# A change to a kernel

A Trainium2 kernel in raw Bass. Each change is traced through the code before it is run; then its result is given, and at the end why.

## The inputs

From the reference program:

~~~python
kernel_name = 'mk_conv_seq_d4_conv_nchw512_r2_6983b7'
~~~

The reference program's inputs, by name, type and shape:

~~~text
x: float32 [8, 256, 32, 32]
L0_conv_w_proj: float32 [256, 768]
L0_conv_b_proj: float32 [768]
L0_conv_w_out: float32 [256, 256]
L0_conv_b_out: float32 [256]
L1_conv_gn_w: float32 [256]
L1_conv_gn_b: float32 [256]
L1_conv_wq: float32 [256, 256]
L1_conv_bq: float32 [256]
L1_conv_wk: float32 [256, 256]
L1_conv_bk: float32 [256]
L1_conv_wv: float32 [256, 256]
L1_conv_bv: float32 [256]
L1_conv_wo: float32 [256, 256]
L1_conv_bo: float32 [256]
L2_conv_f_w: float32 [256, 256]
L2_conv_f_b: float32 [256]
L2_conv_g_w: float32 [256, 256]
L2_conv_g_b: float32 [256]
L2_conv_h_w: float32 [256, 256]
L2_conv_h_b: float32 [256]
L2_conv_o_w: float32 [256, 256]
L2_conv_o_b: float32 [256]
L3_conv_w_qk: float32 [256, 256]
L3_conv_b_qk: float32 [256]
L3_conv_w_v: float32 [256, 256]
L3_conv_b_v: float32 [256]
L3_conv_mix_weight: float32 [2, 32]
L3_conv_w_out: float32 [256, 256]
L3_conv_bn_weight: float32 [256]
L3_conv_bn_bias: float32 [256]
~~~

## The kernel

This version passes the check below. Parts that the changes do not touch are left out, as marked.

~~~python
from contextlib import ExitStack
import concourse.bass as bass
from concourse import mybir
F32 = mybir.dt.float32
F32R = mybir.dt.float32r
ALU = mybir.AluOpType
ACT = mybir.ActivationFunctionType
X = mybir.AxisListType.X
P = 128
B = 8
C = 256
N = 1024
CT = C // P
NT = N // P
# ... lines 15 to 24 left out
UNITS = [(g, half) for g in range(NG) for half in range(2)]
# ... lines 26 to 28 left out
SLOTS = 3
WIN = 16
POOLED = 16
N2 = POOLED * POOLED
# ... lines 33 to 61 left out
def tensor_steps():
    s = []
    for u in UNITS:
# ... lines 65 to 70 left out
        s += [("pv0", *u, NT - 1), ("m0", *next_unit(*u)), ("den0", *u)] if next_unit(*u) else (
# ... lines 72 to 78 stand in the diff
        s += [("m", layer), ("st", layer, 0), ("st", layer, 1)]
        for n in range(2, NT):
            s += [("st", layer, n), ("pv", layer, n - 2)]
# ... lines 82 to 91 stand in the diff
    s = []
# ... lines 93 to 97 left out
            s += [("res_hi", *last_unit(*u))] if last_unit(*u) and jt == 2 else []
# ... lines 99 to 117 stand in the diff
    for u in UNITS:
        last, following = last_unit(*u), next_unit(*u)
# ... lines 120 to 132 left out
    for layer in (1, 2):
# ... lines 134 to 145 left out
        for n in range(NT - 1):
            s += [("rec", layer, 0)] if n == 5 else []
# ... lines 148 to 154 stand in the diff
        s += [("stat", 2, 1, ct) for ct in range(CT)] if layer == 1 else []
# ... lines 156 to 167 stand in the diff
def pool_steps():
    s = []
    for u in UNITS:
        s += [("rows0", *last_unit(*u))] if last_unit(*u) else []
# ... lines 172 to 178 stand in the diff
    if kind in ("s0", "max0"):
# ... lines 180 to 186 stand in the diff
        self.names, self.count, self.place = names, len(names), {n: k + 1 for k, n in enumerate(names)}
        self.head = {n for n in names if of_head(n)}
    def at(self, batch, *name):
        return (batch + (name not in self.head)) * self.count + self.place[name]
    def in_turn(self, turn, *name):
        return (turn + 1) * self.count + self.place[name]
    def start(self, head=True, body=True):
        self.todo = list(self.names)
        self.made = [n for n in self.names if (head if n in self.head else body)]
    def one(self, *name):
        assert self.made.pop(0) == name, name
        steps = self.todo.index(name) + 1
        del self.todo[:steps]
        return steps
def last_readers(name):
    kind, rest = name[0], name[1:]
# ... lines 203 to 209 stand in the diff
        "gn": ("vector", "offset", 1),
# ... lines 211 to 217 stand in the diff
                    L2_h_b, L2_o_w, L2_o_b, L3_w_qk, L3_b_qk, L3_w_v, L3_b_v, L3_mix, L3_w_out,
                    L3_bn_w, L3_bn_b, out):
    tensor, scalar, vector, gps = (Steps(f()) for f in (tensor_steps, scalar_steps, vector_steps, pool_steps))
    tiles = [n for n in tensor.names if not n[0].startswith("pv")]
    place = {n: k for k, n in enumerate(tiles)}
    home, rings = {}, {"whole": 0, "rows": 0, "scores": 0}
    for n in tiles:
        kind, unit, looped = n[0], n[1:3], False
        if kind in ("st0", "den0"):
# ... lines 227 to 229 left out
        elif kind == "m0":
# ... lines 231 to 238 stand in the diff
            home[n] = ((2, 0), (3, 1 - n[2]), (2, 1))[rings[ring] % 3]
# ... lines 240 to 263 left out
    x_v = x.rearrange("b (t p) h w -> b p t (h w)", p=P)
# ... lines 265 to 269 left out
    with ExitStack() as ctx:
# ... lines 271 to 274 left out
        def share(*uses):
            made = {}
            for use in uses[:-1]:
                with ExitStack() as short:
                    for name, shape, dt in use:
                        made[name] = short.enter_context(nc.sbuf_tensor(name, shape, dt))
            for name, shape, dt in uses[-1]:
                made[name] = sb(name, shape, dt)
            return made
# ... lines 284 to 307 left out
        max_in = sb("max_in", [P, N], F32R)
# ... lines 309 to 324 stand in the diff
                       [("qk_r", [P, CT, 2, 2, N], F32R)])
        stage, p0, qk_r, fin_qk = (shared[n] for n in ("stage", "p0", "qk_r", "fin_qk"))
        shared = share([("vh", [P, NT, C], F32R), ("vl", [P, NT, C], F32R), ("ph", [P, 2, N], F32R),
# ... lines 328 to 343 stand in the diff
        pv = ctx.enter_context(nc.psum_tensor("pv", [P, N], F32))
        def where(*name):
            k, half = home[name]
            t = (*tile, pv)[k]
            return t[:] if half is None else t[:, half * HALF:(half + 1) * HALF]
        names = ["bq0", "bk0", "bv0", "bo0", "gnw", "gnb", "bq1", "bk1", "bv1", "bo1", "bq2", "bk2",
                 "bv2", "bo2", "b3", "bnw", "bnb", "bvo0", "bvo1", "bvo2", "scale", "shift", "bnscale", "bnshift"]
        def col(name, ct=None):
            k = 2 * names.index(name)
            return cols[:, k:k + 2] if ct is None else cols[:, k + ct:k + ct + 1]
# ... lines 354 to 360 left out
        kbar, larger, mix_sum, mix_rec, mix_pi = (pairs[:, 22 + 2 * k:24 + 2 * k] for k in range(5))
        logits, mix_e, logits_in = pairs[:, 32:36], pairs[:, 36:40], pairs[:, 40:44]
        win = sb("win", [P, NT * C // WIN])
        win_r = sb("win_r", [P, NT * C // WIN])
# ... lines 365 to 367 left out
        vector_done = sem("vector_done"); pool_done = sem("pool_done")
        w3_kept = sem("w3_kept"); w3_back = sem("w3_back")
        x_loaded = sem("x_loaded"); act_loaded = sem("act_loaded")
# ... lines 371 to 381 left out
        def _(sp):
# ... lines 383 to 406 left out
            def key_ones(g):
                sp.dma_start(stack[IMAX:K0, g, 1].rearrange("p h (a n) -> p (h a) n", n=P).bitcast(F32),
                             ones[0:NMAX, :].rearrange("p (a n) -> p a n", a=1)
                             .broadcast_to((NMAX, G * N // P, P))).then_inc(key_ones_in[g], 16)
            def stack_parts(g):
                parts = qk_r[:, g].rearrange("p t s n -> p (t s) n")
                for h in range(G):
                    for k, pair in enumerate((slice(0, 4, 2), slice(0, 4, 3), slice(1, 3))):
                        sp.dma_start(stack[D * k:D * k + D, g, :, h, :].bitcast(F32),
# ... lines 416 to 439 stand in the diff
                    sp.dma_start(z_dram[n], act[:]).then_inc(z_stored, 16)
                    sp.wait_ge(z_stored, 16 * n)
                sp.dma_start(act[:], x_v[n]).then_inc(act_loaded, 16)
# ... lines 443 to 455 left out
                    sp.wait_ge(tensor_done, tensor.at(B - 1, "smt", 1))
# ... lines 457 to 466 left out
        def _(pool):
# ... lines 468 to 485 left out
            for m, w in ((gn_avg, 8), (heads_mask, D)):
# ... lines 487 to 489 left out
                note(pe.affine_select(out=v, in_=v, compare_op=ALU.is_ge, fill=0.0, base=w - 1,
# ... lines 491 to 499 stand in the diff
                        pe.tensor_tensor(rows0[:], rec0[:].rearrange("p (a n) -> p a n", a=1).broadcast_to((P, HT, P)),
                                         seg_own[:].rearrange("p (t a) -> p t a", a=1).broadcast_to((P, HT, P)), ALU.mult
                                         ).then_inc(pool_done, gps.one("rows0", *last_unit(*u)))
# ... lines 503 to 527 left out
                for k in range(10):
# ... lines 529 to 537 left out
                    for ct in range(CT):
# ... lines 539 to 545 left out
                        pe.tensor_tensor(o, i0, i1, op).then_inc(pool_done, gps.one("pool", k, ct))
                pool.wait_ge(vector_done, vector.at(b, "win_rec", 0))
                w4 = NT * C // WIN // 2
# ... lines 549 to 555 stand in the diff
            ID = ACT.Identity
            def tile_wait(b, *name):
                act_e.wait_ge(tensor_done, tensor.at(b, *name))
                return where(*name)
# ... lines 560 to 587 left out
            sc.activation(b3_parts[:], b3row[:, 0:C], ID).then_inc(setup_scalar, 1)
            act_e.wait_ge(setup_tensor, 12)
            sc.activation(pairs[:, 46:47], ones[:, 0:1], ID).then_inc(scalar_ready, 1)
            def turn(b, first=False, last=False):
                scalar.start(not last, not first)
                def x_hi(k, ct):
# ... lines 594 to 607 stand in the diff
                        act_e.wait_ge(tensor_done, tensor.at(b, "den0", *u))
                    elif adder(*u, max(jt, 1), pair) == "pool":
                        act_e.wait_ge(pool_done, gps.at(b, "add0", *u, max(jt, 1), pair))
# ... lines 611 to 617 left out
                        act_e.wait_ge(tensor_done, tensor.at(b, "pv0", *former[0], former[1]))
# ... lines 619 to 629 left out
                    act_e.wait_ge(tensor_done, tensor.at(b, "pv0", g, half, NT - 1))
# ... lines 631 to 655 left out
                for layer in (1, 2) if not first else ():
# ... lines 657 to 664 left out
                    for t in range(2):
                        for ct in range(CT):
# ... lines 667 to 672 stand in the diff
                    def feat_hi(k):
                        dst = side[:, 0] if layer == 1 else xh
# ... lines 675 to 683 left out
                    def pv_out(half):
# ... lines 685 to 688 left out
                    scale = float(C) ** -0.5 if layer == 1 else 1.0
                    for n in range(NT):
# ... lines 691 to 696 left out
                        scores = tile_wait(b, "st", layer, n)
                        for name in ("exp_hi", "exp") if n < NT - 1 else ("exp", "exp_hi"):
                            dst = ph if name == "exp_hi" else p12
                            sc.activation(dst[:, n % 2, :], scores, ACT.Exp, scale=scale
# ... lines 701 to 707 stand in the diff
                        v_hi(2, 0)
                    feat_hi(1)
                def kt_exp(k):
# ... lines 711 to 719 stand in the diff
                        act_e.wait_ge(x3_stored, 16 * b + 16)
                        act_e.wait_ge(pool_done, gps.at(b, "pool", 9, CT - 1))
                        act_e.wait_ge(vector_done, vector.at(b, "stat", 3, 1, CT - 1))
                    sc.activation((zlast if last else act)[:, ct, :], z, ID
                                  ).then_inc(scalar_done, scalar.one("z_kept", ct))
                head, body = not last, not first
                if first:
# ... lines 727 to 732 stand in the diff
                    if body:
# ... lines 734 to 755 stand in the diff
            with act_e.Fori(0, B - 1) as b:
                turn(b)
            turn(B - 1, last=True)
            act_e.wait_ge(bn_steps, 3)
            sc.activation(y2, veps, ACT.Sqrt).then_inc(bn_steps, 1)
            act_e.wait_ge(bn_steps, 11)
            for b in FIN_ORDER:
# ... lines 763 to 765 left out
                for ct in range(CT):
                    sc.activation(z[:, ct, :], z[:, ct, :], ID, bias=col("bnshift", ct),
                                  scale=col("bnscale", ct)).then_inc(bn_scaled, 1)
        @block.vector
        def _(dve):
            ve = nc.vector
            TT, STT, TS = ve.tensor_tensor, ve.scalar_tensor_tensor, ve.tensor_scalar
# ... lines 773 to 814 left out
            def turn(b, first=False, last=False):
                vector.start(not last, not first)
                def own(*step):
                    dve.wait_ge(vector_done, vector.in_turn(b, *step))
                def batch_of(step):
                    return b + 1 if of_head(step) else b
                def tile_wait(*name):
                    dve.wait_ge(tensor_done, tensor.at(batch_of(name), *name))
                    return where(*name)
                def scalar_wait(*step):
                    dve.wait_ge(scalar_done, scalar.at(batch_of(step), *step))
# ... lines 826 to 832 stand in the diff
                    STT(qk_r[:, g, t, 1, :], tile[slot("qk0", t, g)][:], col(("bq0", "bk0")[t], g),
                        f(qk_r[:, g, t, 0, :]), ALU.add, ALU.subtract).then_inc(vector_done, vector.one("qk0_lo", t, g))
                def max0(g, h, it):
                    t = tile_wait("s0", g, h, it)
# ... lines 837 to 940 left out
                for layer in (1, 2) if not first else ():
# ... lines 942 to 949 left out
                        t = tile_wait("gn")
# ... lines 951 to 953 left out
                        dve.wait_ge(tensor_done, tensor.at(b, "pv_groups"))
# ... lines 955 to 1037 left out
                    for n in range(NT - 1):
# ... lines 1039 to 1045 left out
                        if n == 3:
# ... lines 1047 to 1053 stand in the diff
                    feat_lo(layer + 1, 0)
# ... lines 1055 to 1066 left out
                    t = tile_wait("kt", k)
                    w, wm = kw[:, k * W4:(k + 1) * W4, :], win[:, k * W4:(k + 1) * W4]
                    w_in = t.rearrange("p (w e) -> p w e", e=WIN)
                    ve.tensor_reduce(wm, w_in, X, ALU.max).then_inc(vector_done, vector.one("win_max", k))
                    own("win_max", k)
                    TT(w, w_in, wide(wm), ALU.subtract).then_inc(vector_done, vector.one("kt_sub", k))
                def windows(k):
                    w, ws = kw[:, k * W4:(k + 1) * W4, :], win[:, k * W4:(k + 1) * W4]
                    wr = win_r[:, k * W4:(k + 1) * W4]
                    scalar_wait("kt_exp", k)
                    ve.tensor_reduce(ws, w, X, ALU.add).then_inc(vector_done, vector.one("win_sum", k))
                    own("win_sum", k)
                    ve.reciprocal(wr, ws).then_inc(vector_done, vector.one("win_rec", k))
                def softmax(k):
# ... lines 1081 to 1094 stand in the diff
                        row = slice(2 * b + k, 2 * b + k + 1) if last else bass.ds(2 * b + k, 1)
                        ve.bn_stats(bn_rows[:, ct, row, :], (zlast if last else act)[:, ct, k * HALF:(k + 1) * HALF]
                                    ).then_inc(vector_done, vector.one("z_stat", ct, k))
                head, body = not last, not first
# ... lines 1099 to 1110 left out
                if head:
# ... lines 1112 to 1122 stand in the diff
                       heads_mask[:].rearrange("p (a n) -> p a n", a=1).broadcast_to((P, CT, P)), ALU.mult
# ... lines 1124 to 1132 stand in the diff
                    TT(larger, logits_in[:, 0:2], logits_in[:, 2:4], ALU.max).then_inc(vector_done, vector.one("mix", 1))
                    own("mix", 1)
                    TT(logits[:, 0:2], logits_in[:, 0:2], larger, ALU.subtract).then_inc(vector_done, vector.one("mix", 2))
                    TT(logits[:, 2:4], logits_in[:, 2:4], larger, ALU.subtract).then_inc(vector_done, vector.one("mix", 3))
                    scalar_wait("mix_exp")
                    TT(mix_sum, mix_e[:, 0:2], mix_e[:, 2:4], ALU.add).then_inc(vector_done, vector.one("mix_sum"))
                    own("mix_sum")
                    ve.reciprocal(mix_rec, mix_sum).then_inc(vector_done, vector.one("mix_rec"))
# ... lines 1141 to 1158 stand in the diff
                    max_rows(*UNITS[0])
# ... lines 1160 to 1189 left out
        def _(pe):
            mm = nc.tensor.matmul
            halves = [slice(0, HALF), slice(HALF, N)]
            def three(out, lhs, rhs, first=True, last=True, low=None):
                n = len(lhs[0])
                for m, (a, c) in enumerate(((0, 0), (1, 0), (0, 1))):
                    if c and low:
                        low()
                    for kt_ in range(n):
                        ins = mm(out, lhs[a][kt_], rhs[c][kt_], start=first and kt_ == 0 and m == 0,
                                 stop=last and kt_ == n - 1 and m == 2)
                return ins
# ... lines 1202 to 1240 left out
            def turn(b, first=False, last=False):
# ... lines 1242 to 1244 left out
                def scalar_wait(*step):
                    pe.wait_ge(scalar_done, scalar.at(batch_of(step), *step))
                def vector_wait(*step):
                    pe.wait_ge(vector_done, vector.at(batch_of(step), *step))
                def free(*name, but=None):
                    for engine, count in leavers(b, *name, first=first, last=last):
                        if engine == but:
                            continue
                        pe.wait_ge(scalar_done if engine == "scalar" else vector_done, count)
                    return where(*name)
                kts = range(CT)
                def qk0(t, g):
# ... lines 1257 to 1263 stand in the diff
                        pe.wait_ge(stacked[g][h], 48 * batch_of(("s0", g, h, it)) + 48)
# ... lines 1265 to 1299 left out
                    ins.then_inc(tensor_done, tensor.one("pv0", g, half, jt))
# ... lines 1301 to 1329 left out
                def out0(k):
                    o = free("out0", k)
                    for g, part_w, part in ((0, 0, 0), (0, 1, 0), (0, 0, 1), (1, 0, 0), (1, 1, 0), (1, 0, 1)):
                        if (g, part_w) == (1, 0):
                            if part == 0:
                                scalar_wait("res_hi", 1, k)
                            else:
                                if k == 0:
                                    pe.wait_ge(pool_done, gps.at(b, "res_lo", 1, 0))
                                else:
                                    vector_wait("res_lo", 1, k)
                        for ct in range(CT):
                            ins = mm(o[:, halves[ct]], (wo0h, wo0l)[part_w][:, g, ct * P:(ct + 1) * P],
                                     side[:, part, g, halves[k]], start=(g, part_w, part) == (0, 0, 0),
# ... lines 1344 to 1353 stand in the diff
                    former, following = last_unit(*u), next_unit(*u)
# ... lines 1355 to 1376 left out
                for layer in (1, 2) if not first else ():
# ... lines 1378 to 1383 left out
                           ).then_inc(tensor_done, tensor.one("gn"))
                        vector_wait("gn")
                        mm(o[:, 4:6], gn_avg[:], gsq, start=False, stop=True
                           ).then_inc(tensor_done, tensor.one("pv_groups"))
                    def v_tile(k):
# ... lines 1389 to 1393 left out
                        for q in range(4):
                            j = slice((4 * k + q) * P, (4 * k + q + 1) * P)
                            ins = three(o[:, q * C:(q + 1) * C], [[v[:, kt_, j] for kt_ in kts] for v in feat],
                                        [[w[:, kt_, :] for kt_ in kts] for w in (wh, wl)])
                        ins.then_inc(tensor_done, tensor.one("v", layer, k))
# ... lines 1399 to 1404 stand in the diff
                            o = free("qk", layer, t, ct)
                            for k, s in enumerate(halves):
                                low = None
                                if t == 0 and ct == 0:
                                    scalar_wait("norm_hi", layer, k, CT - 1)
                                    low = lambda: vector_wait("norm_lo", layer, k, CT - 1)
# ... lines 1411 to 1439 left out
                    def values(n):
                        half, jp = divmod(n, 4)
                        scalar_wait("exp_hi", layer, n)
                        vector_wait("exp_lo", layer, n)
                        if n == 4:
# ... lines 1445 to 1450 stand in the diff
                                ins = three(pv[:, halves[ct]], [[v[:, j, ct * P:(ct + 1) * P]] for v in (vh, vl)],
# ... lines 1452 to 1488 left out
                    ins.then_inc(tensor_done, tensor.one("kt", k))
# ... lines 1490 to 1497 left out
                    ins.then_inc(tensor_done, tensor.one("qv"))
# ... lines 1499 to 1509 left out
                    ins.then_inc(tensor_done, tensor.one("mt"))
                def g_tile():
                    vector_wait("kbar")
                    o = free("g")
                    for ct in range(CT):
                        mm(o[:, ct * C:(ct + 1) * C], mtm[:, ct, :], wo3[:, ct, :], start=True, stop=True)
                    mm(o[:, HALF:HALF + 2], mix_own[:], kbar, start=True, stop=True)
                    mm(o[:, HALF + 2:HALF + 4], mix_other[:], kbar, start=True, stop=True
                       ).then_inc(tensor_done, tensor.one("g"))
                def smt_tile(ct):
                    if ct == 0:
                        pe.wait_ge(pool_done, gps.at(b, "sm", 0))
                        vector_wait("sm", 1)
                    o = free("smt", ct)
                    for nt in range(NT):
                        ins = nc.tensor.transpose(o[:, nt * P:(nt + 1) * P], kt[:, nt, ct * P:(ct + 1) * P], ident[:])
# ... lines 1526 to 1549 stand in the diff
                    kt_tile(1)
                    qv_tile()
                if head:
# ... lines 1553 to 1569 stand in the diff
                    m0(*UNITS[0])
# ... lines 1571 to 1595 left out
~~~

## The check

Each version is built for the chip and then run in the instruction-level simulator with its race detector on. The run must end, and the outputs must be finite and agree with the reference within bounds. A version can fail by a data race, a semaphore race, a deadlock, NaN or inf, wrong values, a read of memory that it has not written, or a refusal by the build. The simulator fills memory that was never written with NaN and refuses most reads of bytes that still belong to an earlier tile.

## Change 1, to the kernel above

~~~diff
--- before.py
+++ after.py
@@ -72,7 +72,7 @@
             [("den0", *u), ("pv0", *u, NT - 1)])
     s += [("ex0", *UNITS[-1]), ("out0", 1)]
     for layer in (1, 2):
-        s += [("gn",), ("pv_groups",)] if layer == 1 else [("v", 2, 0)]
+        s += [("gn",), ("pv_groups",)] if layer == 1 else [("v", 2, 0), ("v0", 0), ("v0", 1)]
         s += [("qk", layer, t, ct) for t in range(2) for ct in range(CT)]
         s += [("v", 1, 0)] if layer == 1 else []
         s += [("s", layer, it) for it in range(NT)] + [("v", layer, 1)]
@@ -82,10 +82,9 @@
             s += [("den", layer, 0)] if n == 5 else []
         s += [("pv", layer, NT - 2)]
         s += [("den", layer, 1), ("pv", layer, NT - 1)]
-    s += [("kt", 0), ("qk0", 0, 0), ("qk0", 1, 0), ("kt", 1), ("qv",), ("qk0", 0, 1), ("mt",), ("qk0", 1, 1), ("g",)]
+    s += [("kt", 0), ("qk0", 0, 0), ("qk0", 1, 0), ("kt", 1), ("qv",), ("qk0", 0, 1), ("mt",)]
     for k in range(G * HT):
-        s += {0: [("smt", 0)], 2: [("smt", 1)], 4: [("z", 0)], 6: [("z", 1)], 8: [("v0", 0)], 10: [("v0", 1)],
-              12: [("v0", 2)], 14: [("v0", 3)]}.get(k, [])
+        s += {2: [("g",), ("qk0", 1, 1), ("smt", 0)], 4: [("smt", 1)], 6: [("z", 0)], 9: [("z", 1)]}.get(k, [])
         s += [("s0", *rows_of(UNITS[0], k))]
     return s + [("m0", *UNITS[0])]
 def scalar_steps():
@@ -99,19 +98,21 @@
     s += [("pv0_out", *UNITS[-1]), ("res_hi", *UNITS[-1])]
     for layer in (1, 2):
         s += [("std", layer)] + [("norm_hi", layer, k, ct) for k in range(2) for ct in range(CT)]
-        s += [("qk_hi", layer, t, ct) for t in range(2) for ct in range(CT)]
+        for t in range(2):
+            for ct in range(CT):
+                s += [("qk_hi", layer, t, ct)] + ([("v0_kept", ct)] if (layer, t) == (2, 0) else [])
         s += [("v_hi", 1, 0)] if layer == 1 else []
         s += [("v_hi", layer, 1), ("exp_table", layer)]
         for n in range(NT - 1):
             s += [("exp_hi", layer, n), ("exp", layer, n)]
             s += [("pv_out", layer, 0)] if n == NT // 2 else []
-            s += [("x_hi", n // 2, n % 2)] if layer == 2 and n < 4 else []
+            s += [("x_hi", n // 2, n % 2)] if layer == 1 and n < 4 else []
         s += [("feat_hi", layer + 1, 0, ct) for ct in range(CT)] + [("exp", layer, NT - 1), ("exp_hi", layer, NT - 1)]
         s += [("pv_out", layer, 1)] + ([("v_hi", 2, 0)] if layer == 1 else [])
         s += [("feat_hi", layer + 1, 1, ct) for ct in range(CT)]
-    s += [("qk0_hi", 0, 0), ("kt_exp", 0), ("qk0_hi", 1, 0), ("kt_exp", 1), ("qk0_hi", 0, 1), ("qk0_hi", 1, 1)]
-    s += [("mix_exp",), ("g_hi", 0), ("g_hi", 1), ("smt_hi", 0), ("smt_hi", 1), ("z_kept", 0), ("z_kept", 1)]
-    s += [("v0_kept", k) for k in range(4)]
+    s += [("qk0_hi", 0, 0), ("kt_exp", 0), ("qk0_hi", 1, 0), ("kt_exp", 1), ("qk0_hi", 0, 1), ("qk0_full", 0)]
+    s += [("mix_exp",), ("g_kept", 0), ("g_kept", 1), ("qk0_hi", 1, 1), ("qk0_full", 1)]
+    s += [("smt_kept", 0), ("smt_kept", 1), ("z_kept", 0), ("z_kept", 1)]
     return s + [("max_cols", *UNITS[0], t) for t in range(HT)]
 def vector_steps():
     s = []
@@ -148,7 +149,7 @@
             s += [("out", layer, 0), ("x", layer, 0, 0), ("x", layer, 0, 1)] if n == 6 else []
             s += [("exp_lo", layer, n)] + ([("add", layer, n)] if n % 4 else [])
             s += [("fold", layer)] if n == 3 else []
-            s += [("x_lo", n // 2, n % 2)] if layer == 2 and n < 4 else []
+            s += [("x_lo", n // 2, n % 2)] if layer == 1 and n < 4 else []
         s += [("stat", layer + 1, 0, ct) for ct in range(CT)] + [("feat_lo", layer + 1, 0, ct) for ct in range(CT)]
         s += [("add", layer, NT - 1), ("exp_lo", layer, NT - 1)]
         s += [("rec", layer, 1), ("out", layer, 1), ("x", layer, 1, 0), ("x", layer, 1, 1)]
@@ -156,12 +157,11 @@
     s += [("feat_lo", 3, 1, ct) for ct in range(CT)]
     s += [("win_max", 0), ("kt_sub", 0)] + [("qk0_lo", 0, 0)]
     s += [("stat", 3, 1, ct) for ct in range(CT)] + [("mv", 3, 0), ("mv", 3, 1), ("qk0_lo", 1, 0)]
-    s += [("win_max", 1), ("kt_sub", 1), ("qv_in",), ("win_sum", 0), ("win_rec", 0), ("win_sum", 1), ("win_rec", 1)]
-    s += [("mt_in",), ("kbar",), ("sm", 1), ("qk0_lo", 0, 1)] + [("mix", k) for k in range(4)] + [("mix_sum",), ("mix_rec",), ("mix_pi",), ("qk0_lo", 1, 1)]
-    s += [("smt_lo", 0), ("g_lo", 0), ("g_lo", 1)]
+    s += [("win_max", 1), ("kt_sub", 1), ("win_sum", 0), ("win_rec", 0), ("qv_in",), ("win_sum", 1), ("win_rec", 1)]
+    s += [("mt_in",), ("kbar",), ("sm", 1)]
     for k in range(G * HT):
-        s += {2: [("smt_lo", 1)], 8: [("z_stat", 0, 0), ("z_stat", 0, 1)],
-              11: [("z_stat", 1, 0), ("z_stat", 1, 1)]}.get(k, [])
+        s += [("mix", n) for n in range(4)] + [("mix_sum",), ("mix_rec",), ("mix_pi",)] if k == 2 else []
+        s += {10: [("z_stat", 0, 0), ("z_stat", 0, 1)], 13: [("z_stat", 1, 0), ("z_stat", 1, 1)]}.get(k, [])
         s += [("max0", *rows_of(UNITS[0], k))]
     s += [(n, *UNITS[0]) for n in ("neg_hi", "neg_copy", "neg_lo")]
     return s + [("max_rows", *UNITS[0], h) for h in range(G // 2)]
@@ -172,7 +172,7 @@
         for jt in range(1, summed(*u)):
             s += [("add0", *u, jt, pair) for pair in range(2) if adder(*u, jt, pair) == "pool"]
             s += [("res_lo", *last_unit(*u))] if last_unit(*u) and jt == 2 else []
-    s += [("pool", k, ct) for k in range(10) for ct in range(CT)] + [("sm", 0)]
+    s += [("pool", k, ct) for k in range(10) for ct in range(CT)] + [("sm", 0), ("qk0_lo", 0, 1), ("qk0_lo", 1, 1)]
     return s
 def of_head(name):
     kind, unit = name[0], name[1:3]
@@ -180,7 +180,7 @@
         return name[1] == 0 and name[3] < HT
     if kind in ("m0", "neg_hi", "neg_copy", "neg_lo", "max_rows", "max_cols"):
         return unit == UNITS[0]
-    return kind in ("qk0", "v0", "qk0_hi", "v0_kept", "qk0_lo", "x_hi", "x_lo")
+    return kind in ("qk0", "v0", "qk0_hi", "qk0_full", "v0_kept", "qk0_lo", "x_hi", "x_lo")
 class Steps:
     def __init__(self, names):
         assert len(set(names)) == len(names)
@@ -203,7 +203,7 @@
     if kind == "m0":
         return ("vector", "max_rows", *rest, G // 2 - 1), ("scalar", "max_cols", *rest, HT - 1)
     return ({
-        "qk0": ("vector", "qk0_lo", *rest), "v0": ("scalar", "v0_kept", *rest),
+        "qk0": ("vector", "qk0_lo", *rest) if rest[-1:] == (0,) else ("scalar", "qk0_full", *rest[:1]), "v0": ("scalar", "v0_kept", *rest),
         "s0": ("vector", "max0", *rest),
         "st0": ("scalar", "exp0", *rest), "den0": ("vector", "rec0", *rest),
         "ex0": ("vector", "res", *rest), "out0": ("vector", "x1", *rest, CT - 1),
@@ -211,7 +211,7 @@
         "qk": ("vector", "qk_lo", *rest), "s": ("vector", "max", *rest), "v": ("vector", "v_lo", *rest),
         "m": ("vector", "max_in", *rest), "st": ("scalar", "exp" if rest[-1:] != (NT - 1,) else "exp_hi", *rest), "den": ("vector", "out", *rest),
         "kt": ("vector", "kt_sub", *rest), "qv": ("vector", "qv_in"), "mt": ("vector", "kbar"),
-        "g": ("vector", "g_lo", CT - 1), "smt": ("vector", "smt_lo", *rest), "z": ("scalar", "z_kept", *rest),
+        "g": ("scalar", "g_kept", CT - 1), "smt": ("scalar", "smt_kept", *rest), "z": ("scalar", "z_kept", *rest),
     }[kind],)
 def conv_seq_kernel(nc, x, L0_w_proj, L0_b_proj, L0_w_out, L0_b_out, L1_gn_w, L1_gn_b, L1_wq, L1_bq,
                     L1_wk, L1_bk, L1_wv, L1_bv, L1_wo, L1_bo, L2_f_w, L2_f_b, L2_g_w, L2_g_b, L2_h_w,
@@ -231,8 +231,8 @@
             looped = unit != UNITS[0]
         elif kind == "ex0":
             looped = next_unit(*unit) not in (None, UNITS[-1])
-        if kind in ("qv", "mt", "g", "z", "v0"):
-            home[n] = (SLOTS, n[1] % 2 if kind == "v0" else None)
+        if kind in ("qv", "mt", "g", "z") or n == ("v0", 0):
+            home[n] = (SLOTS, None)
             continue
         ring = ("scores" if kind in ("st0", "den0") else "rows") if looped else "whole"
         if ring == "scores":
@@ -309,16 +309,21 @@
         bn_rows = sb("bn_rows", [P, CT, 2 * B, 6])
         rec0 = sb("rec0", [P, P])
         act = sb("act", [P, CT, N])
-        shared = share([("raw", [P, N], F32)], [("gh", [P, CT, C], F32R), ("gl", [P, CT, C], F32R)])
-        raw, gh, gl = shared["raw"], shared["gh"], shared["gl"]
+        shared = share([("g_pi", [P, CT, C], F32)], [("raw", [P, N], F32)])
+        raw, g_pi = shared["raw"], shared["g_pi"]
         shared = share([("x_in", [P, CT, N], F32)], [("v0", [P, NT, C], F32)])
         x_in, v0 = shared["x_in"], shared["v0"]
         shared = share([("xh", [P, CT, N], F32R), ("xl", [P, CT, N], F32R)],
+                       [("smt", [P, CT, N], F32), ("qk_full", [P, 2, N], F32)],
                        [("fin_split", [P, 2, CT, N], F32)], [("acc0", [P, 2, 2, N], F32)])
-        xh, xl, acc0, fin_split = (shared[n] for n in ("xh", "xl", "acc0", "fin_split"))
+        xh, xl, acc0, fin_split, smt, qk_full = (
+            shared[n] for n in ("xh", "xl", "acc0", "fin_split", "smt", "qk_full"))
         shared = share([("side_front", [P, 3 * N + HALF], F32), ("rows0", [P, HT, P], F32)],
+                       [("w3f", [P, CT, 2 * C], F32), ("wo3", [P, CT, C], F32), ("xp", [P, CT, N2], F32),
+                        ("row_sum", [P, CT, 32, POOLED], F32), ("qv", [P, 2, 2 * C], F32)],
                        [("fin_side", [P, 2, CT, N], F32)], [("side", [P, 2, CT, N], F32R)])
-        side, rows0, fin_side = shared["side"], shared["rows0"], shared["fin_side"]
+        side, rows0, fin_side, w3f, wo3, xp, row_sum, qv = (
+            shared[n] for n in ("side", "rows0", "fin_side", "w3f", "wo3", "xp", "row_sum", "qv"))
         shared = share([("stage", [P, 32 * C], F32)],
                        [("p0", [P, DEPTH, 2, N], F32)],
                        [("fin_qk", [P, 2, 2, CT, N], F32)],
@@ -328,16 +333,14 @@
                         ("pl", [P, 2, N], F32R), ("p12", [P, 2, N], F32), ("tmp", [P, N], F32),
                         ("acc", [P, N], F32)],
                        [("before_kt", [P, 8 * N], F32), ("kt", [P, NT, C], F32), ("mtm", [P, CT, P], F32),
-                        ("gap", [P, 2 * N - CT * P], F32), ("w3f", [P, CT, 2 * C], F32), ("wo3", [P, CT, C], F32),
-                        ("xp", [P, CT, N2], F32), ("row_sum", [P, CT, 32, POOLED], F32), ("qv", [P, 2, 2 * C], F32)],
+                        ("gap", [P, 2 * N - CT * P], F32), ("x0", [P, 2, CT, N], F32R)],
                        [("zlast", [P, CT, N], F32), ("before_fin", [P, 2 * N], F32), ("fin_rest", [P, 3, 2, CT, N], F32)],
                        [("stack", [P, NG, 2, G, N], F32R)])
         vh, vl, ph, pl, p12, tmp, acc = (shared[n] for n in ("vh", "vl", "ph", "pl", "p12", "tmp", "acc"))
-        kt, zlast, qv, xp, row_sum, mtm, w3f, wo3 = (
-            shared[n] for n in ("kt", "zlast", "qv", "xp", "row_sum", "mtm", "w3f", "wo3"))
+        kt, zlast, mtm, x0 = (shared[n] for n in ("kt", "zlast", "mtm", "x0"))
         fin_rest, stack = shared["fin_rest"], shared["stack"]
-        fin = [(v[:, 0], v[:, 1]) for v in (fin_qk[:, 0], fin_qk[:, 1], fin_side, fin_rest[:, 0],
-                                            fin_rest[:, 1], fin_rest[:, 2], fin_split)]
+        fin = [(v[:, 0], v[:, 1]) for v in (fin_qk[:, 0], fin_qk[:, 1], fin_rest[:, 2], fin_rest[:, 0],
+                                            fin_rest[:, 1], fin_side, fin_split)]
         fin.append((zlast[:], act[:]))
         FIN_ORDER = [B - 1, *range(B - 1)]
         tile = [ctx.enter_context(nc.psum_tensor(f"tile{k}", [P, N], F32)) for k in range(SLOTS)]
@@ -416,24 +419,28 @@
                                      parts[D * h:D * h + D, pair, :].bitcast(F32)).then_inc(stacked[g][h], 16)
             def turn(n, first=False, last=False):
                 batch = n - 1
+                if not first and not last:
+                    sp.wait_ge(tensor_done, tensor.at(batch, "pv0", *UNITS[-1], NT - 1))
+                    sp.dma_start(x_in[:], x_v[n]).then_inc(x_loaded, 16)
                 if not first:
-                    sp.wait_ge(tensor_done, tensor.at(batch, "pv0", *UNITS[-1], NT - 1))
+                    sp.wait_ge(tensor_done, tensor.at(batch, "v", 2, 1))
                     sp.dma_start(w3f[:], w3f_dram).then_inc(w3_back, 16)
                     sp.dma_start(wo3[:], wo3_dram).then_inc(w3_back, 16)
                 if last:
                     return
                 if not first:
-                    sp.dma_start(x_in[:], x_v[n]).then_inc(x_loaded, 16)
                     sp.wait_ge(vector_done, vector.at(batch, "x", 2, 1, 1))
                     sp.dma_start(x3_dram[n], act[:]).then_inc(x3_stored, 16)
                     sp.wait_ge(tensor_done, tensor.at(batch, "pv", 2, NT - 1))
                 key_ones(0)
                 sp.wait_ge(vector_done, vector.at(n, "qk0_lo", 1, 0))
                 stack_parts(0)
-                if not first:
+                if first:
+                    sp.wait_ge(tensor_done, tensor.at(n, "qk0", 1, 1))
+                else:
                     sp.wait_ge(tensor_done, tensor.at(batch, "smt", 1))
                 key_ones(1)
-                sp.wait_ge(vector_done, vector.at(n, "qk0_lo", 1, 1))
+                sp.wait_ge(pool_done, gps.at(n, "qk0_lo", 1, 1))
                 stack_parts(1)
                 if not first:
                     sp.wait_ge(vector_done, vector.at(batch, "z_stat", CT - 1, 1))
@@ -491,9 +498,16 @@
                                       pattern=[[w, P // w], [0, w]], channel_multiplier=-1))
             note(pe.memset(segment[:], 0.0))
             note(pe.memset(segment[:, D - SEG:D], 1.0))
-            pe.memset(win_r[:, 0:1], 1.0).then_inc(pool_done, gps.count)
-            with pool.Fori(0, B) as b:
-                gps.start()
+            def turn(b, first=False, last=False):
+                gps.start(not last, not first)
+                def qk0_lo(t):
+                    pool.wait_ge(scalar_done, scalar.at(b + 1, "qk0_full", t))
+                    pe.tensor_tensor(qk_r[:, 1, t, 1, :], qk_full[:, t, :], qk_r[:, 1, t, 0, :].bitcast(F32), ALU.subtract
+                                     ).then_inc(pool_done, gps.one("qk0_lo", t, 1))
+                if first:
+                    qk0_lo(0)
+                    qk0_lo(1)
+                    return
                 for u in UNITS:
                     if last_unit(*u):
                         pool.wait_ge(vector_done, vector.at(b, "rec0", *last_unit(*u)))
@@ -549,7 +563,14 @@
                 w = kt[:, 0:NT // 2, :].rearrange("p t (w e) -> p (t w) e", e=WIN)
                 pe.tensor_tensor(w, w, win_r[:, 0:w4].rearrange("p (w a) -> p w a", a=1).broadcast_to((P, w4, WIN)),
                                  ALU.mult).then_inc(pool_done, gps.one("sm", 0))
+                if not last:
+                    qk0_lo(0)
+                    qk0_lo(1)
                 assert not gps.made
+            turn(-1, first=True)
+            with pool.Fori(0, B - 1) as b:
+                turn(b)
+            turn(B - 1, last=True)
         @block.scalar
         def _(act_e):
             sc = nc.scalar
@@ -594,14 +615,17 @@
                     if (k, ct) == (0, 0):
                         act_e.wait_ge(x_loaded, 16 * (b + 1) + 16)
                     s = slice(k * HALF, (k + 1) * HALF)
-                    sc.activation(side[:, 0, ct, s], x_in[:, ct, s], ID).then_inc(scalar_done, scalar.one("x_hi", k, ct))
+                    sc.activation(x0[:, 0, ct, s], x_in[:, ct, s], ID).then_inc(scalar_done, scalar.one("x_hi", k, ct))
                 def qk0_hi(t, g):
                     sc.activation(qk_r[:, g, t, 0, :], tile_wait(b + 1, "qk0", t, g), ID, bias=col(("bq0", "bk0")[t], g)
                                   ).then_inc(scalar_done, scalar.one("qk0_hi", t, g))
+                def qk0_full(t):
+                    sc.activation(qk_full[:, t, :], where("qk0", t, 1), ID, bias=col(("bq0", "bk0")[t], 1)
+                                  ).then_inc(scalar_done, scalar.one("qk0_full", t))
                 def v0_kept(k):
                     if k == 0:
                         act_e.wait_ge(vector_done, vector.at(b + 1, "x_lo", 1, CT - 1))
-                    sc.activation(v0[:, 2 * k:2 * k + 2, :].rearrange("p t n -> p (t n)"),
+                    sc.activation(v0[:, 4 * k:4 * k + 4, :].rearrange("p t n -> p (t n)"),
                                   tile_wait(b + 1, "v0", k), ID).then_inc(scalar_done, scalar.one("v0_kept", k))
                 def kept(u, jt, pair):
                     if jt >= summed(*u):
@@ -667,6 +691,8 @@
                             sc.activation(qk_r[:, ct, t, 0, :], tile_wait(b, "qk", layer, t, ct), ID,
                                           bias=col(f"b{'qk'[t]}{layer}", ct)
                                           ).then_inc(scalar_done, scalar.one("qk_hi", layer, t, ct))
+                            if (layer, t) == (2, 0) and not last:
+                                v0_kept(ct)
                     def v_hi(l, k):
                         sc.activation(vh[:, 4 * k:4 * k + 4, :].rearrange("p t n -> p (t n)"),
                                       tile_wait(b, "v", l, k), ID).then_inc(scalar_done, scalar.one("v_hi", l, k))
@@ -701,7 +727,7 @@
                                           ).then_inc(scalar_done, scalar.one(name, layer, n))
                         if n == NT // 2:
                             pv_out(0)
-                        if layer == 2 and n < 4 and not last:
+                        if layer == 1 and n < 4 and not last:
                             x_hi(n // 2, n % 2)
                     pv_out(1)
                     if layer == 1:
@@ -711,9 +737,9 @@
                     act_e.wait_ge(vector_done, vector.at(b, "kt_sub", k))
                     v = kt[:, 4 * k:4 * k + 4, :].rearrange("p t n -> p (t n)")
                     sc.activation(v, v, ACT.Exp).then_inc(scalar_done, scalar.one("kt_exp", k))
-                def smt_hi(ct):
-                    sc.activation(xh[:, ct, :], tile_wait(b, "smt", ct), ID
-                                  ).then_inc(scalar_done, scalar.one("smt_hi", ct))
+                def smt_kept(ct):
+                    sc.activation(smt[:, ct, :], tile_wait(b, "smt", ct), ID
+                                  ).then_inc(scalar_done, scalar.one("smt_kept", ct))
                 def z_kept(ct):
                     z = tile_wait(b, "z", ct)
                     if ct == 0 and not last:
@@ -727,6 +753,8 @@
                     for k in range(2):
                         for ct in range(CT):
                             x_hi(k, ct)
+                    v0_kept(0)
+                    v0_kept(1)
                 for t in range(2):
                     if head:
                         qk0_hi(t, 0)
@@ -734,22 +762,24 @@
                         kt_exp(t)
                 if head:
                     qk0_hi(0, 1)
-                    qk0_hi(1, 1)
+                    qk0_full(0)
                 if body:
                     act_e.wait_ge(vector_done, vector.at(b, "mix", 3))
                     sc.activation(mix_e, logits, ACT.Exp).then_inc(scalar_done, scalar.one("mix_exp"))
                     act_e.wait_ge(vector_done, vector.at(b, "mix_pi"))
                     gt = tile_wait(b, "g")
                     for ct in range(CT):
-                        sc.activation(gh[:, ct, :], gt[:, ct * C:(ct + 1) * C], ID, scale=mix_pi[:, ct:ct + 1]
-                                      ).then_inc(scalar_done, scalar.one("g_hi", ct))
-                    smt_hi(0)
-                    smt_hi(1)
+                        sc.activation(g_pi[:, ct, :], gt[:, ct * C:(ct + 1) * C], ID, scale=mix_pi[:, ct:ct + 1]
+                                      ).then_inc(scalar_done, scalar.one("g_kept", ct))
+                if head:
+                    qk0_hi(1, 1)
+                    qk0_full(1)
+                if body:
+                    smt_kept(0)
+                    smt_kept(1)
                     z_kept(0)
                     z_kept(1)
                 if head:
-                    for k in range(4):
-                        v0_kept(k)
                     max_cols(b + 1, *UNITS[0])
                 assert not scalar.made
             turn(-1, first=True)
@@ -826,7 +856,7 @@
                 def x_lo(k, ct):
                     scalar_wait("x_hi", k, ct)
                     s = slice(k * HALF, (k + 1) * HALF)
-                    TT(side[:, 1, ct, s], x_in[:, ct, s], f(side[:, 0, ct, s]), ALU.subtract
+                    TT(x0[:, 1, ct, s], x_in[:, ct, s], f(x0[:, 0, ct, s]), ALU.subtract
                        ).then_inc(vector_done, vector.one("x_lo", k, ct))
                 def qk0_lo(t, g):
                     scalar_wait("qk0_hi", t, g)
@@ -1047,7 +1077,7 @@
                             own("add", layer, 3)
                             TT(acc[:, 0:HALF], acc[:, 0:HALF], acc[:, HALF:], ALU.add
                                ).then_inc(vector_done, vector.one("fold", layer))
-                        if layer == 2 and n < 4 and not last:
+                        if layer == 1 and n < 4 and not last:
                             x_lo(n // 2, n % 2)
                     own("x", layer, 0, 1)
                     statistics(layer + 1, 0)
@@ -1081,14 +1111,6 @@
                     w, wr = kw[:, k * W4:(k + 1) * W4, :], win_r[:, k * W4:(k + 1) * W4]
                     own("win_rec", k)
                     TT(w, w, wide(wr), ALU.mult).then_inc(vector_done, vector.one("sm", k))
-                def smt_lo(ct):
-                    scalar_wait("smt_hi", ct)
-                    TT(xl[:, ct, :], where("smt", ct), f(xh[:, ct, :]), ALU.subtract
-                       ).then_inc(vector_done, vector.one("smt_lo", ct))
-                def g_lo(ct):
-                    scalar_wait("g_hi", CT - 1)
-                    STT(gl[:, ct, :], where("g")[:, ct * C:(ct + 1) * C], mix_pi[:, ct:ct + 1], f(gh[:, ct, :]),
-                        ALU.mult, ALU.subtract).then_inc(vector_done, vector.one("g_lo", ct))
                 def z_stat(ct):
                     scalar_wait("z_kept", ct)
                     for k in range(2):
@@ -1112,11 +1134,11 @@
                     qk0_lo(1, 0)
                 if body:
                     window_maxima(1)
+                    windows(0)
                     t = tile_wait("qv")
                     TT(qv[:], t.rearrange("p (t n) -> p t n", t=2),
                        b3row[:].rearrange("p (a n) -> p a n", a=1).broadcast_to((P, 2, 2 * C)), ALU.add
                        ).then_inc(vector_done, vector.one("qv_in"))
-                    windows(0)
                     windows(1)
                     t = tile_wait("mt")
                     TT(mtm[:], t[:, 0:CT * P].rearrange("p (t n) -> p t n", t=CT),
@@ -1124,9 +1146,7 @@
                        ).then_inc(vector_done, vector.one("mt_in"))
                     TT(kbar, t[:, HALF:HALF + CT], col("b3"), ALU.add).then_inc(vector_done, vector.one("kbar"))
                     softmax(1)
-                if head:
-                    qk0_lo(0, 1)
-                if body:
+                def mixing():
                     t = tile_wait("g")
                     ve.tensor_copy(logits_in, t[:, HALF:HALF + 4]).then_inc(vector_done, vector.one("mix", 0))
                     own("mix", 0)
@@ -1141,18 +1161,11 @@
                     own("mix_rec")
                     STT(mix_pi, mix_e[:, 0:2], float(D) ** -0.5, mix_rec, ALU.mult, ALU.mult
                         ).then_inc(vector_done, vector.one("mix_pi"))
-                    own("mix_pi")
-                if head:
-                    qk0_lo(1, 1)
-                if body:
-                    smt_lo(0)
-                    g_lo(0)
-                    g_lo(1)
                 for k in range(G * HT):
                     if body and k == 2:
-                        smt_lo(1)
-                    if body and k in (8, 11):
-                        z_stat((k - 8) // 3)
+                        mixing()
+                    if body and k in (10, 13):
+                        z_stat((k - 10) // 3)
                     if head:
                         max0(*rows_of(UNITS[0], k))
                 if head:
@@ -1257,7 +1270,7 @@
                     o = free("qk0", t, g)
                     for s in halves:
                         ins = three(o[:, s], [[w[:, kt_, t, g * P:(g + 1) * P] for kt_ in kts] for w in (w0h, w0l)],
-                                    [[side[:, part, kt_, s] for kt_ in kts] for part in range(2)])
+                                    [[x0[:, part, kt_, s] for kt_ in kts] for part in range(2)])
                     ins.then_inc(tensor_done, tensor.one("qk0", t, g))
                 def s0(g, h, it):
                     if it == 0 or it == HT:
@@ -1344,10 +1357,14 @@
                                      stop=(g, part) == (1, 1))
                     ins.then_inc(tensor_done, tensor.one("out0", k))
                 def v0_tile(k):
+                    if k == 0:
+                        vector_wait("x_lo", 1, CT - 1)
+                        if not first:
+                            scalar_wait("pv_out", 1, 1)
                     o = free("v0", k)
-                    for q in range(2):
-                        i = slice((2 * k + q) * P, (2 * k + q + 1) * P)
-                        ins = three(o[:, q * C:(q + 1) * C], [[side[:, part, kt_, i] for kt_ in kts] for part in range(2)],
+                    for q in range(4):
+                        i = slice((4 * k + q) * P, (4 * k + q + 1) * P)
+                        ins = three(o[:, q * C:(q + 1) * C], [[x0[:, part, kt_, i] for kt_ in kts] for part in range(2)],
                                     [[w[:, kt_, 2, :] for kt_ in kts] for w in (w0h, w0l)])
                     ins.then_inc(tensor_done, tensor.one("v0", k))
                 for u in UNITS if not first else ():
@@ -1399,6 +1416,9 @@
                     if layer == 2:
                         vector_wait("feat_lo", 2, 0, CT - 1)
                         v_tile(0)
+                        if not last:
+                            v0_tile(0)
+                            v0_tile(1)
                     for t in range(2):
                         wh, wl = wqk[layer, "qk"[t], "h"], wqk[layer, "qk"[t], "l"]
                         for ct in range(CT):
@@ -1445,6 +1465,8 @@
                             scalar_wait("pv_out", layer, 0)
                         if n == 0:
                             vector_wait("v_lo", layer, 1)
+                            if layer == 2 and not last:
+                                scalar_wait("v0_kept", 0)
                         for q in range(2):
                             j = 2 * jp + q
                             for ct in range(CT):
@@ -1526,24 +1548,20 @@
                     ins.then_inc(tensor_done, tensor.one("smt", ct))
                 def z_tile(ct):
                     o = free("z", ct)
-                    for kt_, part_g, part in ((0, 0, 0), (0, 1, 0), (0, 0, 1), (1, 0, 0), (1, 1, 0), (1, 0, 1)):
-                        if ct == 0 and (part_g, part) == (1, 0) and kt_ == 0:
-                            vector_wait("g_lo", 1)
-                        elif ct == 0 and (kt_, part_g, part) == (1, 0, 0):
-                            scalar_wait("smt_hi", 1)
-                        elif ct == 0 and (kt_, part) == (1, 1):
-                            vector_wait("smt_lo", 1)
-                        elif ct == 0 and (kt_, part_g, part) == (0, 0, 0):
-                            scalar_wait("smt_hi", 0)
+                    for kt_ in kts:
+                        if ct == 0:
+                            scalar_wait("smt_kept", kt_)
                         for s in halves:
-                            ins = mm(o[:, s], (gh, gl)[part_g][:, kt_, ct * P:(ct + 1) * P], (xh, xl)[part][:, kt_, s],
-                                     start=(kt_, part_g, part) == (0, 0, 0), stop=(kt_, part) == (1, 1))
+                            ins = mm(o[:, s], g_pi[:, kt_, ct * P:(ct + 1) * P], smt[:, kt_, s],
+                                     start=kt_ == 0, stop=kt_ == CT - 1)
                     ins.then_inc(tensor_done, tensor.one("z", ct))
                 head, body = not last, not first
+                if first:
+                    v0_tile(0)
+                    v0_tile(1)
                 if body:
                     kt_tile(0)
                 if head:
-                    vector_wait("x_lo", 1, CT - 1)
                     qk0(0, 0)
                     qk0(1, 0)
                 if body:
@@ -1553,17 +1571,15 @@
                     qk0(0, 1)
                 if body:
                     mt_tile()
-                if head:
-                    qk0(1, 1)
-                if body:
-                    g_tile()
                 for k in range(G * HT):
-                    if body and k in (0, 2):
-                        smt_tile(k // 2)
-                    if body and k in (4, 6):
-                        z_tile((k - 4) // 2)
-                    if head and k in (8, 10, 12, 14):
-                        v0_tile((k - 8) // 2)
+                    if body and k == 2:
+                        g_tile()
+                    if head and k == 2:
+                        qk0(1, 1)
+                    if body and k in (2, 4):
+                        smt_tile(k // 2 - 1)
+                    if body and k in (6, 9):
+                        z_tile(k // 3 - 2)
                     if head:
                         s0(*rows_of(UNITS[0], k))
                 if head:
~~~

### Trace

1. The diff in order.
 - `tensor_steps`: `v0` becomes two tiles in layer 2; `g`, `qk0 1 1`, `smt`, `z` move into the `s0` loop.
 - `scalar_steps`, `vector_steps`, `pool_steps`: `x_hi`/`x_lo` move to layer 1; `v0_kept`, `qk0_full`, `g_kept`, `smt_kept` are new or moved; the `lo` of g=1 goes to the Pool.
 - `of_head`, `last_readers`, `home`: `qk0_full` joins the head; `v0 0` uses `pv`, `v0 1` the whole ring.
 - SBUF: `g_pi`, `smt`, `qk_full`, `x0` are new; `w3f`, `wo3`, `xp`, `row_sum`, `qv` move onto `side`; `fin` entries 2 and 5 swap.
 - SP: waits of `x_in`, `w3f`, `key_ones(1)`, `stack_parts(1)`.
 - Pool: turns instead of one loop; the `pool_done` increment of `gps.count` is dropped.
 - Scalar, Vector and TensorE bodies follow the lists; `z` becomes a plain fp32 product.

2. Space and offsets, in units of N fp32. The side group is w3f 1 + wo3 0.5 + xp 0.5 + row_sum 1 + qv 1 = 4, equal to `side`. The large group is 8 + 2 + mtm and gap 2 + x0 4 = 16, as before. `smt` 2 + `qk_full` 2 = 4, equal to xh + xl. `g_pi` is 0.5 inside raw's 1. Nothing grows.

3. Does the Pool count still start right? Before, setup added `gps.count`. Now `turn(-1, first=True)` calls `gps.start(True, False)`. The list ends in `sm 0, qk0_lo 0 1, qk0_lo 1 1`, so the first `one` returns count-1 and the second 1: total count. Turn 0 body names sit at `(0+1)*count + place`. The last name of each turn 0..6 is again `qk0_lo 1 1`, and the last turn ends at `sm 0`. Counts agree. Whether a setup line waited for the old increment is left out.

4. Do the lists match the calls? First turn, Scalar: four `x_hi`, `v0_kept 0,1`, `qk0_hi 00, 10, 01`, `qk0_full 0`, `qk0_hi 11`, `qk0_full 1`; the filtered list gives that. Tensor at k=2 makes g, qk0(1,1), smt(2//2-1=0); k=4 smt 1; k=6 z(0); k=9 z(1). The list has the same. Vector `z_stat` at 10 and 13 gives ct 0 and 1. At n=3 both list and code have `fold` before `x_lo`. No assertion trips.

5. `x0` lies at 12N..16N, which is `stack[:,1,1]` if the stack is 16N deep with four heads. Can `key_ones(1)` destroy it before `qk0(1,1)` reads it? In the first turn SP waits for `tensor.at(n, "qk0", 1, 1)`; otherwise for `smt 1`, which TensorE issues after qk0(1,1). The Trainium skill's TensorE page says matmuls complete in program order. `stack_parts(1)` comes later still. In the other direction, `x_hi` writes x0 at layer 1, n=0, after `exp` has waited on a layer 1 score tile, hence after all `st0` reads of the stack. Both directions hold.

6. `w3f` now covers `side`. The last `side` readers are the layer 2 feature matmuls, `v 2 1` last; SP waits `tensor.at(batch, "v", 2, 1)`. `qv` at 3N..4N is written by `qv_in`, far after. `row_sum` and `xp` are written by the Pool; its wait before pool step 0 is left out. It pools the layer 2 result, whose `x` steps follow `v_lo 2 1`. The next `res_hi` overwrites w3f only after `exp0`, behind the tensor work of kt, mt and g. The setup store of w3f and its wait are left out.

7. `v0` early: `v0_kept` writes bytes of `x_in`. It waits for `x_lo 1 CT-1`, the last reader; the DMA into `x_in` waited for the last `pv0`. PSUM: `v0 0` lands in `pv`. Could pv of layer 1 still be read there? `scalar_wait("pv_out", 1, 1)` stands before `free`. Could pv of layer 2 overwrite it? At n=0 `scalar_wait("v0_kept", 0)` is added. `batch_of` gives b+1 for this head name, so the value is `(b+1)*count+place`, reached within this turn.

8. Does the new ring tile deadlock layer 2? Slots: v20 a, v0_1 b, qk00 c, qk01 a, qk10 b. qk10 waits `v0_kept 1`, which Scalar makes after `qk_hi 2 0 1`; that needs only qk01, which needs `v_lo 2 0`. No cycle. In the last turn v0 is absent; `leavers(..., last=last)` takes that flag, its body is left out, and it already had to skip other head tiles.

9. Tail ring: kt0 a, q00 b, q10 c, kt1 a, q01 b, s0_0 c, s0_1 a, q11 b, smt0 c, s0_2 a, s0_3 b, smt1 c. q11 needs `qk0_full 0`, which Scalar makes before `mix_exp`. g needs `kbar`, before `max0`. `mixing` runs after two `max0`; both s0 tiles precede g. s0_3 needs `qk0_full 1`, behind `g_kept` and `mix_pi`, which need only g. z_kept's `x3_stored` is issued before key_ones. Every arrow points back.

10. What holds pv0 back now? Formerly v0_kept stood between z and pv0. Now z1 in `pv` is read by `z_kept 1`. pv0 needs exp0 of Scalar, which is after z_kept 1 and max_cols. Ordered.

11. `qk_full` is written after TensorE's qk0(0,1), so after both kt tiles that read xl. The Pool waits `scalar.at(b+1, "qk0_full", t)`, a cumulative count that also covers qk0_hi. Both operands are SBUF, so the rule of the Trainium skill's PSUM page that GpSimd cannot touch PSUM is kept. Its read must end before acc0 is rewritten. `acc0[:,1]` is the overlapping half. If p0 covers all of qk_r, its writes need the stacked DMA, which waits for the Pool's count; the index of acc0 and that wait are left out. The `smt` half is read by z before attention starts.

12. z: `g_pi` and `smt` are both fp32, each half is one bank, and start is at kt_=0 and stop at 1. ct=0 waits `smt_kept 0`, then 1; g_kept precedes both on Scalar. g's reader mix 0 precedes mix_pi, so `g_kept` frees the tile. `mix_pi` lost its `own`, but no Vector reader remains.

13. fin: entry 2 becomes 12N..16N, idle in the last turn after attention; entry 5 becomes side, whose wo3 and qv readers end before smt 1. The load waits are partly left out but include smt 1.

14. No fault follows from the printed lines. The riskiest new access is the SP write of `stack[:,1,1]` over `x0`, closed by the waits on `qk0 1 1` and `smt 1`; the second is the Pool read of `qk_full` against acc0, supported by the stacking chain. The forecast is a pass, with residual risk of a data race.

Verdict before the run: it passes the check (chance of passing: 73 in 100).

### Result

The version passed the check. It also gave the right result on a Trainium2 chip.

## Why change 1 passed

A near version failed with a data race:

~~~text
RaceCondition: Single-core race (core 0)
WRITE(stack) without proper synchronization with prior op READ(x0) which is PE instruction #147, but this WRITE is only synchronized with PE instructions through #128. The current op is SDMA packets on HWDGE queue of SP (qSPDynamicHW) engines 0,1,2,3,4,5,6,7,8,9,10,11,12,13,14,15 (#61 on engine 0).
Prior Instruction I-4465 :  PE Matmult out=[dt.float32@tile2_set:[[1024, 128], [1, 512]]] in=[dt.float32r@x0_set:[[4096, 128], [1, 512]], dt.float32r@w0l_set+384:[[1536, 128], [1, 128]]] start_tensor_calc=False stop_tensor_calc=False tile_size=(128, 128) tile_position=(0, 0) 
[cut]
~~~

From that version to this one:

~~~diff
--- before.py
+++ after.py
@@ -436,5 +436,7 @@
                 sp.wait_ge(vector_done, vector.at(n, "qk0_lo", 1, 0))
                 stack_parts(0)
-                if not first:
+                if first:
+                    sp.wait_ge(tensor_done, tensor.at(n, "qk0", 1, 1))
+                else:
                     sp.wait_ge(tensor_done, tensor.at(batch, "smt", 1))
                 key_ones(1)
~~~

The easiest place to break is the new home of `x0`. In its group it follows `before_kt` (8N), `kt` (2N) and `mtm` plus `gap` (2N), so it fills 12N..16N. `stack` is `[P, NG, 2, G, N]`, 16N in all, and `stack[:, 1, 1]`, which `key_ones(1)` writes by DMA, is the same 12N..16N. `qk0(1, 1)` still reads `x0`.

In later turns `tensor.at(batch, "smt", 1)` covers that read: TensorE issues `smt 1` after `qk0(1, 1)`, and the Trainium skill's TensorE page says matmuls complete in program order. The first turn makes no `smt`; there `sp.wait_ge(tensor_done, tensor.at(n, "qk0", 1, 1))` covers the read.

The near version had only `if not first:`. In its first turn the last wait before `key_ones(1)` was on `qk0_lo 1 0`, which covers TensorE only through `qk0(1, 0)`. The message agrees: WRITE(stack) from SP's queue, READ(x0) by PE #147, ordered only through #128. The operand `w0l_set+384` is t=1, g=1 (256 + 128), hence `qk0(1, 1)`. The write is likely `key_ones(1)`, since `stack_parts(1)` waits for the Pool's `qk0_lo 1 1`, which follows that tile. The rule is code plus message: a DMA that writes bytes which another engine reads under another name must be ordered behind the last reader, here by a wait covering it.

The trace in hindsight. The forecast was right. Step 5 decided it: it placed `x0` on `stack[:,1,1]` and quoted both the first-turn wait and the `smt 1` wait, and the first of these is exactly the branch the near version lacks. Step 1 misstates one item: `smt` and `z` were already in the `s0` loop, at k 0, 2, 4 and 6, and only change places in it; of the four, only `g` and `qk0 1 1` move into the loop. Nothing in the forecast rests on that. The recounts agree: 4N side group, 16N large group, Pool steps of count-1 then 1, the ring order, and 12N..16N for `fin` entry 2. Steps 3, 6, 8, 11 and 13 leaned partly on left-out lines: setup waits, the Pool's wait before pooling, `leavers`, the `acc0` index and its wait, and the final load waits. The clean run with the race detector settles those doubts for this schedule in the simulator; the chip's right result adds that its values came out right there.

To carry over. When a buffer moves onto bytes that a DMA fills under another name, check in every peeled turn that the DMA waits for the buffer's last reader; a wait that stands behind `if not first:`, as that on `smt 1` did, does not serve the first turn.
